# A change to a kernel

A Trainium2 kernel in raw Bass for eight cores. Each change is traced through the code before it is run; then its result is given, and at the end why.

## The inputs

From the reference program:

~~~python
kernel_name = 'mk_xattn_ffn_d2_seqx_r8_b441b2'
~~~

The reference program's inputs, by name, type and shape, before any split over the cores:

~~~text
x: float32 [16, 64, 512]
ctx_4096: float32 [16, 64, 512]
pos_BxS2: int32 [16, 64]
mask_BxSxS2_ik0: int32 [16, 64, 64]
L0_xattn_Wq: float32 [512, 4096]
L0_xattn_Wk: float32 [512, 1024]
L0_xattn_Wv: float32 [512, 1024]
L0_xattn_Wo: float32 [4096, 512]
L0_ffn_w_gate: float32 [256, 512]
L0_ffn_s_wgate: float32 [256]
L0_ffn_w_up: float32 [256, 512]
L0_ffn_s_wup: float32 [256]
L0_ffn_w_down: float32 [512, 256]
L0_ffn_s_wdown: float32 [512]
L0_ffn_inv_gate: float32 [512]
L0_ffn_inv_up: float32 [512]
L0_ffn_inv_inter: float32 [256]
L1_xattn_Wq: float32 [1536, 512]
L1_xattn_Wk: float32 [384, 512]
L1_xattn_Wv: float32 [384, 512]
L1_xattn_Wo: float32 [512, 1536]
L1_ffn_gate: float32 [8, 16]
L1_ffn_kernel: float32 [512, 512]
L1_ffn_bias: float32 [512]
L1_ffn_lora_A: float32 [16, 32, 512]
L1_ffn_lora_B: float32 [16, 512, 32]
L1_ffn_lora_A_shared: float32 [32, 512]
L1_ffn_lora_B_shared: float32 [512, 32]
~~~

## The kernel

This version passes the check below. Parts that the changes do not touch are left out, as marked.

~~~python
from contextlib import ExitStack
import concourse.bass as bass
from concourse import mybir
P = 128
F32 = mybir.dt.float32
F32R = mybir.dt.float32r
BF16 = mybir.dt.bfloat16
I32 = mybir.dt.int32
U32 = mybir.dt.uint32
ALU = mybir.AluOpType
ACT = mybir.ActivationFunctionType
AX = mybir.AxisListType.X
CORES = 8
B, S, E = 16, 64, 512
NB = B // CORES
KE = E // P
# ... lines 17 to 22 left out
NLORA, RANK = 16, 32
HIDDEN = -1e18
LEFT, RIGHT = slice(0, E // 2), slice(E // 2, E)
D0, G0 = 128, 8
D1, G1 = 96, 4
HPG = 4
# ... lines 29 to 33 left out
GROUPS = G0 + G1
RAW_SLOTS, RING_SLOTS = 9, 3
UNITS_SPLIT = (0, 1, 2, 3, 4, 5, 6)
SECOND_SPLIT = ["KX", "r0", "VX", "r1", "r2", "r3"]
CHUNKS = [("K0", P, KE, E)]
OUT_LAG = 4
SIDE = ["V0", None, "K1", "V1"] + [f"o{_g}" for _g in range(G0)]
for _g in range(G0):
    _beside = [(SIDE[_g], P, KE, E)] if SIDE[_g] else []
    _query = [(f"q{_g}", P, KE, HPG * D0)]
    CHUNKS += _query + _beside if _g else _beside + _query
CHUNKS += [("o4", P, KE, E)]
CHUNKS += [("DN", P, INTER // P, E), ("o5", P, KE, E), ("o6", P, KE, E), ("GU", P, KE, 2 * INTER), ("o7", P, KE, E)]
CHUNKS += [("KX", P, KE, G1 * D1), ("VX", P, KE, G1 * D1)]
CHUNKS += [(f"r{_g}", P, KE, HPG * D1) for _g in range(G1)] + [("A", P, KE, E), ("B", P, KE, E)]
CHUNKS += [(f"p{_g}", P, THIRDS, E) for _g in range(G1)] + [("KN", P, KE, E)]
NAMES = [c[0] for c in CHUNKS]
# ... lines 51 to 57 stand in the diff
USED = [f"o{_u}" for _u in UNITS_SPLIT] + SECOND_SPLIT
# ... lines 59 to 65 stand in the diff
ROW_PARTS = [("inv_gate", E), ("inv_up", E), ("inv_inter", INTER), ("s_gate_up", 2 * INTER), ("s_down", E), ("bias", E)]
def row_at(part):
    at = 0
    for name, n in ROW_PARTS:
        if name == part:
            return at, n
        at += n
def need(eng, sem, value):
    if value > 0:
        eng.wait_ge(sem, value)
def build(nc, x, ctxT, pos, mask, table, rows, gcol, eye32, las, lbs, w, out):
    with ExitStack() as ctx:
# ... lines 78 to 81 left out
        def bank(name, n=1):
            return ctx.enter_context(nc.psum_tensor(name, [P, n, 512], F32))
        raw = sb("raw", [P, RAW_SLOTS, 2048])
        ring_h = sb("ring_h", [P, RING_SLOTS, 2048], F32R)
        ring_l = sb("ring_l", [P, RING_SLOTS, 2048], F32R)
        kept = sb("kept", [P, 2, KE * G1 * D1])
        ctx_f = sb("ctx_f", [P, KE, P])
        x_f = sb("x_f", [P, KE, P])
        xres = sb("xres", [P, E])
        xn = sb("xn", [P, E])
# ... lines 92 to 95 left out
        ident = sb("ident", [P, P])
# ... lines 97 to 107 left out
        q_int = sb("q_int", [P, 2, KE, P], F32R)
        ae = sb("ae", [P, KE, 2 * RANK])
        be = sb("be", [P, E])
        ax = sb("ax", [P, P])
        gates = sb("gates", [P, NLORA * RANK // P])
        eyes = sb("eyes", [P, RANK])
# ... lines 114 to 117 left out
        rstd = sb("rstd", [P, 1])
# ... lines 119 to 130 left out
        ps_t = bank("ps_t")[:, 0, :]
        ps_s = bank("ps_s")[:, 0, :]
        ps_p = bank("ps_p")[:, 0, :]
        ps_a = bank("ps_a", 2)
        ps_y = bank("ps_y")[:, 0, :]
        raw_loaded = [[sem(f"raw_loaded{i}_{h}") for h in range(2)] for i in range(RAW_SLOTS)]
        k0_loaded = [sem(f"k0_loaded{k}") for k in range(KE)]
        kept_loaded = [[sem(f"kept_loaded{i}_{h}") for h in range(2)] for i in range(len(KEPT))]
        s = {n: sem(n) for n in [
            "ctx_loaded", "x_loaded", "pos_loaded", "mask_loaded", "rope_loaded", "lora_loaded", "stored",
            "raw_used", "down_used", "w_scaled", "w_hi", "w_lo",
# ... lines 142 to 149 stand in the diff
        r_loaded = {n: sem(f"{n}_loaded") for n, _ in ROW_PARTS}
        taken = [s["proj_taken0"], s["proj_taken1"]]
        gate_xs, up_xs = sm[:, 0, :], sm[:, 1, :]
        xb = xn[:, 0:E // 2].bitcast(BF16)
# ... lines 154 to 160 stand in the diff
        k0T = kT[:, :].rearrange("p (g n) -> p g n", g=G0)
        k1T = kT[:, :].rearrange("p (g c n) -> p g c n", g=G1, c=2)
        def v1(t):
            return t[:, 0:NB * G1 * D1].rearrange("p (b n) -> p b n", b=NB)
        def raw_view(name):
            rows_, blocks, cols = SHAPE[name]
            at = kept[:, KEPT.index(name), :] if name in KEPT else raw[:, RAWS.index(name) % RAW_SLOTS, :]
            return at[0:rows_, 0:blocks * cols].rearrange("p (k n) -> p k n", k=blocks)
        def parts(name):
            rows_, blocks, cols = SHAPE[name]
            both = (t[0:rows_, SPLIT.index(name) % RING_SLOTS, 0:blocks * cols] for t in (ring_h, ring_l))
            return tuple(t.rearrange("p (k n) -> p k n", k=blocks) for t in both)
        def used(name):
            if name == "GU":
                return f["up_mm"], 1
            if name == "DN":
                return f["down"], 2
            if name in USED:
                return s["ring_used"], USED.index(name) + 1
            return s["raw_used"], WHOLE.index(name) + 1
# ... lines 181 to 183 left out
        def halves_done(name, h):
            return 2 * SPLIT.index(name) + h + 1
        def split_done(eng, name):
            eng.wait_ge(s["w_lo"], halves_done(name, 1))
        def proj(name, cols=512):
            return ps_proj[:, PROJ.index(name) % 2, 0:cols]
        def proj_free(eng, name):
            n = PROJ.index(name)
            need(eng, taken[n % 2], n // 2)
        def proj_ready(name):
            if name in ("KX", "VX"):
                return s["proj_ready"], ("KX", "VX").index(name) + 1
            return used({"KL": "KX", "VL": "VX"}.get(name, name))
        def proj_out(name):
            n = PROJ.index(name)
# ... lines 199 to 201 left out
        def staged_free(eng, name):
            n = STAGED.index(name)
            if n >= 2:
                last = STAGED[n - 2]
                if last in ROTATED:
                    eng.wait_ge(s["rotated"], ROTATED.index(last) + 1)
                else:
                    eng.wait_ge(s["turn_ready"], TURNS.index(last) + 1)
        def scores_bank(u):
            return proj(f"r{G1 - 2}") if u == GROUPS - 1 else ps_s
        def x_halves():
            return [t[:, 0:E // 2].rearrange("p (k n) -> p k n", k=KE // 2) for t in (ps_t, ps_a[:, 1, :])]
# ... lines 214 to 221 stand in the diff
        def load_weight(sp, name):
            for h in range(2):
                if name in KEPT:
                    sp.dma_start(half(raw_view(name), h), half(w[name], h)).then_inc(kept_loaded[KEPT.index(name)][h], 16)
                    continue
                n = RAWS.index(name)
                if n >= RAW_SLOTS and h == 0:
                    last = RAWS[n - RAW_SLOTS]
                    if last in WHOLE:
                        sp.wait_ge(s["raw_used"], WHOLE.index(last) + 1)
                    elif last in FOLDED:
                        sp.wait_ge(s["fold_mm"], FOLDED.index(last) + 1)
                    else:
                        split_done(sp, last)
                sp.dma_start(half(raw_view(name), h), half(w[name], h)).then_inc(raw_loaded[n % RAW_SLOTS][h], 16)
        def loaded(name, h):
            if name in KEPT:
                return kept_loaded[KEPT.index(name)][h], 16
            n = RAWS.index(name)
            return raw_loaded[n % RAW_SLOTS][h], 16 * (n // RAW_SLOTS + (n % RAW_SLOTS != 0))
        @block.sync
        def _(sp):
            sp.dma_start(pos_raw[:, :], pos).then_inc(s["pos_loaded"], 16)
            sp.dma_start(ctx_f[:, :, :], ctxT).then_inc(s["ctx_loaded"], 16)
            for k in range(KE):
                sp.dma_start(raw_view("K0")[:, k, :], w["K0"][:, k, :]).then_inc(k0_loaded[k], 16)
            sp.dma_start(xres[:, :], x).then_inc(s["x_loaded"], 16)
            for h in range(2):
                sp.dma_start(mask_raw[64 * h:64 * h + 64, :], mask).then_inc(s["mask_loaded"], 16)
            for name in NAMES[1:]:
                load_weight(sp, name)
                for part in {"q7": ["s_down"], "VX": ["inv_gate", "inv_up", "inv_inter", "s_gate_up"], "p3": ["bias"]}.get(name, []):
                    at, n = row_at(part)
                    sp.dma_start(row[part][:, :], rows[at:at + n].partition_broadcast(P)).then_inc(r_loaded[part], 16)
                if name == "B":
                    for dst, src in [(gates[:, :], gcol), (eyes[:, :], eye32), (be[RANK:2 * RANK, :], lbs),
                                     (ae[:, :, RANK:2 * RANK], las.rearrange("p (k n) -> p k n", k=KE))]:
                        sp.dma_start(dst, src).then_inc(s["lora_loaded"], 16)
            for n, (_, cc) in enumerate(out_parts()):
                sp.wait_ge(s["out_ready"], n + 1)
                sp.dma_start(out[:, cc], xres[:, cc]).then_inc(s["stored"], 16)
            sp.wait_ge(s["stored"], 16 * OUT_PARTS)
        def pe_whole(pe, job, name, src, which=(0, 1)):
            w_ = raw_view(name)
            n = SHAPE[name][2]
            for h in which:
                if h == 0:
                    proj_free(pe, job)
                pe.wait_ge(*loaded(name, h))
                for k in (2 * h, 2 * h + 1):
                    last = pe.matmul(proj(job, n), src[:, k, :], w_[:, k, :], start=k == 0, stop=k == KE - 1)
            if 1 in which:
                last.then_inc(s["raw_used"] if job in WHOLE else s["proj_ready"], 1)
        def pe_split(pe, job, name, which=(0, 1)):
            wh, wl = parts(name)
            n = SHAPE[name][2]
            for h in which:
                if h == 0:
                    proj_free(pe, job)
# ... lines 281 to 292 stand in the diff
            w_ = raw_view(name)
            for h in which:
                if h == 0:
                    proj_free(pe, name)
                if name != "K0":
                    pe.wait_ge(*loaded(name, h))
                for k in (2 * h, 2 * h + 1):
                    if name == "K0":
                        pe.wait_ge(k0_loaded[k], 16)
                    for i in range(HPG):
                        last = pe.matmul(proj(name)[:, i * P:i * P + P], w_[:, k, i * P:i * P + P], src[:, k, :],
# ... lines 304 to 306 left out
        def pe_turn(pe, name, pieces):
            n = TURNS.index(name)
            need(pe, s["turn_taken"], n)
            pe.wait_ge(s["ident_ready"], 1)
            for i, src in enumerate(pieces):
                last = pe.transpose(ps_t[0:src.shape[1], i * P:i * P + P], src, ident[:, :])
# ... lines 313 to 316 left out
        def pe_turn_x(pe, name, n):
            if name != "x0":
                need(pe, s["turn_taken"], TURNS.index(name))
            pe.wait_ge(s["ident_ready"], 1)
            for h, ps in enumerate(x_halves()):
                if name == "x2" and h:
                    pe.wait_ge(s["x_centred"], 1)
                else:
                    pe.wait_ge(s["x_normed"], {"x0": 1, "x2": 3, "x3": 4}[name] + h)
                for i in range(KE // 2):
                    k = KE // 2 * h + i
                    last = pe.transpose(ps[:, i, :], xn[:, k * P:k * P + P], ident[:, :])
                last.then_inc(s["x0_turned"] if name == "x0" else s["turn_ready"] if h else s["x_half"], 1)
        def x_copied(eng, n, h):
            if n == 1:
                eng.wait_ge(s["x_copied_act"], h + 1)
            else:
                eng.wait_ge(*((s["x_copied_act"], n + 1) if h else (s["x_copied"], n - 1)))
        def pe_scores(pe, u):
# ... lines 336 to 343 left out
            else:
                pe.wait_ge(s["turn_taken"], TURNS.index(f"r{u - G0}") + 1)
                pe.wait_ge(*(proj_out(f"r{G1 - 2}") if u == GROUPS - 1 else (s["exps"], 4 * u)))
# ... lines 347 to 358 left out
        def pe_attend(pe, u):
# ... lines 360 to 373 left out
            last.then_inc(s["attn"], 1)
        def out_weights(u):
            return f"o{u}" if u < G0 else f"p{u - G0}"
        def pe_output(pe, u, blocks=range(HPG)):
            name = out_weights(u)
            n = SHAPE[name][1]
            pe.wait_ge(s["at_taken"], u + 1)
            need(pe, s["at_taken_dve"], u - G0 + 1)
            if name in SPLIT:
                wh, wl = parts(name)
                for k in blocks:
                    pe.wait_ge(s["w_lo"], halves_done(name, k // 2))
                    pe.matmul(ps_y, at_h[:, u % 3, k, :], wh[:, k, :], start=False, stop=False)
                    pe.matmul(ps_y, at_h[:, u % 3, k, :], wl[:, k, :], start=False, stop=False)
                pe.wait_ge(s["at_lo"], u + 1)
                for k in blocks:
                    last = pe.matmul(ps_y, at_l[:, u % 3, k, :], wh[:, k, :], start=False, stop=u == G0 - 1 and k == n - 1)
                if n - 1 in blocks:
                    last.then_inc(s["ring_used"], 1)
                return
            for k in blocks:
                if k >= n:
                    continue
                if k % 2 == 0:
                    pe.wait_ge(*loaded(name, k // 2))
                last = pe.matmul(ps_y, at[:, u % 2, k, :], raw_view(name)[:, k, :], start=False, stop=u in (G0 - 1, GROUPS - 1) and k == n - 1)
# ... lines 400 to 408 left out
        def pe_fold(pe, name):
            n = FOLDED.index(name)
            if n == 0:
                pe.wait_ge(s["lora_loaded"], 64)
                pe.wait_ge(s["turn_taken"], TURNS.index("r3") + 1)
            need(pe, s["fold_taken"], n)
            pe.wait_ge(s["folded"], n + 1)
            if n:
                last = pe.matmul(ps_t[0:RANK, :], eyes[:, :], raw_view(name)[:, 0, :], start=True, stop=True)
            else:
# ... lines 419 to 424 stand in the diff
                if m == 0 and k % (KE // 2) == 0:
                    pe.wait_ge(f["qT_gate_ok"], k // (KE // 2) + 1)
                pe.matmul(ps_a[:, m, 0:INTER], q_int[:, m, k, :], high[:, k, cc], start=k == 0, stop=False)
                last = pe.matmul(ps_a[:, m, 0:INTER], q_int[:, m, k, :], low[:, k, cc], start=False, stop=k == KE - 1)
            return last
        def pe_warm(pe, n, ps=ps_p):
            for _ in range(n):
                pe.matmul(ps[:, 0:P], ident[:, :], ident[:, :], start=True, stop=True)
        def pe_warm_after(pe, ps, *steps):
# ... lines 434 to 436 left out
        def pe_residual(pe):
            pe.matmul(ps_y, ident[:, :], xres[:, :], start=True, stop=False)
        @block.tensor
        def _(pe):
# ... lines 441 to 446 left out
            for i in range(2):
                last = pe.transpose(ps_s[:, i * P:i * P + P], rope[:, i * D0:i * D0 + D0], ident[:, :])
# ... lines 449 to 453 left out
            x_copied(pe, 1, 1)
            pe_heads(pe, "q0", x_f)
            pe_heads(pe, "q1", x_f)
            pe_scores(pe, 0)
            for i in range(2, G0):
                pe_heads(pe, f"q{i}", x_f, (0,))
                if i > 2:
                    pe_scores(pe, i - 1)
                pe_heads(pe, f"q{i}", x_f, (1,))
# ... lines 463 to 493 left out
            pe.wait_ge(s["turn_taken"], TURNS.index("KX") + 1)
# ... lines 495 to 514 left out
            pe.wait_ge(s["turn_taken"], TURNS.index("inter") + 1)
            for n, (dst, cc) in enumerate(out_parts(ps_p)):
                for k in range(INTER // P):
                    pe.matmul(dst, iqT_int[:, k, :], dn_h[:, k, cc], start=k == 0, stop=False)
                    last = pe.matmul(dst, iqT_int[:, k, :], dn_l[:, k, cc], start=False, stop=k == INTER // P - 1)
                last.then_inc(f["down"], 1)
            pe_warm(pe, 4, ps_a[:, 0, :])
            pe.wait_ge(s["x_added"], 2)
            pe_residual(pe)
            pe_turn_x(pe, "x2", 2)
            pe_split(pe, "KL", "KX")
            pe_split(pe, "r0", "r0")
            pe_turn_staged(pe, "KL", D1)
            pe_split(pe, "VL", "VX", (0,))
            pe_turn_staged(pe, "r0", D1)
            pe_split(pe, "VL", "VX", (1,))
            pe_scores(pe, G0)
            pe_split(pe, "r1", "r1")
            pe_split(pe, "r2", "r2", (0,))
            pe_turn_staged(pe, "r1", D1)
            pe_split(pe, "r2", "r2", (1,))
            pe_scores(pe, G0 + 1)
            pe_probsT(pe, G0)
            pe_turn_staged(pe, "r2", D1)
            pe_split(pe, "r3", "r3", (0,))
            pe_attend(pe, G0)
            pe_split(pe, "r3", "r3", (1,))
            pe_scores(pe, G0 + 2)
            pe_turn_staged(pe, "r3", D1)
# ... lines 544 to 553 left out
            pe_output(pe, G0 + 1, (2,))
            pe_probsT(pe, G0 + 3)
            pe_output(pe, G0 + 2, (0, 1))
            pe_attend(pe, G0 + 3)
            pe_output(pe, G0 + 2, (2,))
            pe_fold(pe, "B")
            pe_output(pe, G0 + 3)
            pe_warm(pe, WARM_LAST)
            pe.wait_ge(s["fold_taken"], 2)
# ... lines 563 to 593 stand in the diff
            else:
                act.wait_ge(*loaded(name, h))
            n = SPLIT.index(name)
            if n >= RING_SLOTS:
                act.wait_ge(*used(SPLIT[n - RING_SLOTS]))
            act.activation(half(parts(name)[0], h), half(raw_view(name), h), ACT.Copy).then_inc(s["w_hi"], 1)
        def act_x_copy(act):
            for h, ps in enumerate(x_halves()):
                act.wait_ge(s["x0_turned"], h + 1)
# ... lines 603 to 610 stand in the diff
        def act_v0(act, i):
            act.wait_ge(*proj_ready(f"V{i}"))
            act.activation(v[:, 512 * i:512 * i + 512], proj(f"V{i}"), ACT.Copy).then_inc(taken[PROJ.index(f"V{i}") % 2], 1)
        def act_qT(act, u):
            name, dim = f"r{u - G0}", D1
            act.wait_ge(s["turn_ready"], TURNS.index(name) + 1)
            need(act, s["scores"], u - 1)
            act.activation(qT[0:dim, u % 2, :].rearrange("p (b h q) -> p h b q", b=NB, h=HPG),
                           ps_t[0:dim, :].rearrange("p (h b q) -> p h b q", b=NB, h=HPG), ACT.Copy).then_inc(s["turn_taken"], 1)
        def act_exp(act, u, which=range(4)):
# ... lines 621 to 625 left out
            for i in which:
                dst = sm[:, u % 2, i * n:i * n + n]
                act.activation(dst, dst if u < G0 else scores_bank(u)[:, i * n:i * n + n], ACT.Exp, bias=negmax[:, u % 2, i:i + 1],
                               accum_out=sums[:, u % 2, i:i + 1]).then_inc(s["exps"], 1)
        def act_pT(act, u):
            n = 256 if u < G0 else 512
            act.wait_ge(s["probsT"], u + 1)
            need(act, s["attn"], u)
            act.activation(pT[:, 0:n], ps_p[:, 0:n], ACT.Copy).then_inc(s["pT_taken"], 1)
        def attn_ends(u, b):
            if u < G0:
                dst = at_h[:, u % 3, :, :] if u in UNITS_SPLIT else at[:, u % 2, :, :]
                return [(dst.rearrange("p h (b q) -> p b h q", b=NB),
                         ps_a[:, :, 0:256].rearrange("p b (h q) -> p b h q", h=HPG))]
            dst = at[:, u % 2, :, S * b:S * b + S]
            src = ps_a[:, b, 0:256].rearrange("p (h q) -> p h q", h=HPG)
            n = P - D1
            return [(dst[0:D1, 0:THIRDS, :], src[0:D1, 0:THIRDS, :])] + \
                   [(dst[D1:P, i, :], src[n * i:n * i + n, THIRDS, :]) for i in range(THIRDS)]
        def attn_free(eng, u):
            if u in UNITS_SPLIT and u >= 3:
                eng.wait_ge(*used(out_weights(u - 3)))
            elif u >= G0 + 1:
                eng.wait_ge(*used(out_weights(u - 2)))
        def act_attn(act, u):
            act.wait_ge(s["attn"], u + 1)
            attn_free(act, u)
            for dst, src in attn_ends(u, 0):
                last = act.activation(dst, src, ACT.Copy)
            last.then_inc(s["at_taken"], 1)
        def act_k1T(act, name, src):
            act.wait_ge(s["turn_ready"], TURNS.index(name) + 1)
            act.wait_ge(s["scores"], G0)
            act.activation(k1T[0:D1, :, src, :], ps_t[0:D1, :].rearrange("p (g n) -> p g n", g=G1), ACT.Copy)\
               .then_inc(s["turn_taken"], 1)
# ... lines 661 to 663 left out
        def act_v1(act, job, src):
            act.wait_ge(*proj_ready(job))
            act.wait_ge(s["attn"], G0)
            if job == "VL":
                act.wait_ge(s["ln_rstd"], 3)
            for dst, ps, scale in v1_ends(job, src, v):
                last = act.activation(dst, ps, ACT.Copy, scale=scale if job == "VL" else 1.0)
            last.then_inc(taken[PROJ.index(job) % 2], 1)
        def act_keys(act, name):
            act.wait_ge(*proj_ready(name))
            staged_free(act, name)
            if name == "KL":
                act.wait_ge(s["ln_rstd"], 3)
            act.activation(staged_at(name)[:, 0:G1 * D1], proj(name, G1 * D1), ACT.Copy, scale=rstd[:, :] if name == "KL" else 1.0)\
               .then_inc(taken[PROJ.index(name) % 2], 1)
        @block.scalar
        def _(act):
            act.wait_ge(s["rope_turned"], 1)
            act.activation(ropeT[:, :, :], ps_s[:, 0:2 * P].rearrange("p (c n) -> p c n", c=2), ACT.Copy).then_inc(s["rope_ready"], 1)
# ... lines 683 to 705 left out
            for name in ("GU", "DN", "KX"):
# ... lines 707 to 710 left out
            act.wait_ge(s["ln_rstd"], 2)
            act.activation(xb[:, RIGHT], centred[:, RIGHT], ACT.Copy, scale=rstd[:, :]).then_inc(f["xb_act"], 1)
            act_keys(act, "KX")
            act_k1T(act, "KX", 0)
            act.activation(xres[:, :], ps_y, ACT.Copy).then_inc(f["residual"], 1)
            act.wait_ge(f["rscale"], 1)
            act.activation(up_xs, up_xs, ACT.Copy, scale=rscale[:, 1:2], bias=ROUND).then_inc(f["q_up"], 1)
            for h, ps in enumerate(gate_halves()):
                act.wait_ge(f["qT_gate"], h + 1)
                act.activation(q_int[:, 0, KE // 2 * h:KE // 2 * h + KE // 2, :], ps, ACT.Copy, bias=-ROUND).then_inc(f["qT_gate_ok"], 1)
# ... lines 721 to 723 left out
            for h in range(2):
                act_hi(act, "r0", h)
            act.wait_ge(s["turn_ready"], TURNS.index("inter") + 1)
            act.activation(iqT_int, ps_t[:, 0:INTER].rearrange("p (k n) -> p k n", k=INTER // P), ACT.Copy, bias=-ROUND)\
               .then_inc(s["turn_taken"], 1)
            act_v1(act, "VX", 0)
            for h in range(2):
                act_hi(act, "VX", h)
            act_centre(act)
            act_x(act, "x2")
            act_keys(act, "KL")
            act_hi(act, "r1", 0)
            act_hi(act, "r1", 1)
            act_k1T(act, "KL", 1)
            act_hi(act, "r2", 0)
            act_qT(act, G0)
            act_hi(act, "r2", 1)
            act_v1(act, "VL", 1)
            act_hi(act, "r3", 0)
            act_hi(act, "r3", 1)
            act_exp(act, G0)
            act_qT(act, G0 + 1)
            act_pT(act, G0)
# ... lines 747 to 768 stand in the diff
        def half_lo(eng, name, h):
            eng.wait_ge(s["w_hi"], halves_done(name, h))
            ph, pl = parts(name)
            return sub_lo(eng, half(pl, h), half(raw_view(name), h), half(ph, h))
        def dve_lo(dve, name, *which):
            for h in which:
                half_lo(dve, name, h).then_inc(s["w_lo"], 1)
        def dve_norm(dve, n, beside=()):
            src = ps_y if n in (2, 4) else xres
            if n == 3:
                dve.wait_ge(s["ln_stats"], 4)
                dve.bn_aggr(mv[:, :], stats[:, :, :]).then_inc(s["ln_aggr"], 1)
            else:
                dve.bn_stats(stats[:, 0, :], src[:, :]).then_inc(s["ln_stats"], 1)
                dve.wait_ge(s["ln_stats"], {1: 1, 2: 2, 4: 5}[n])
                dve.bn_aggr(mv[:, :], stats[:, 0, :]).then_inc(s["ln_aggr"], 1)
            dve.wait_ge(s["ln_aggr"], n)
            for cc in {3: (LEFT,), 4: (LEFT, RIGHT)}.get(n, ()):
                dve.tensor_scalar(xn[:, cc], src[:, cc], mv[:, 0:1], None, ALU.subtract).then_inc(s["x_normed"], 1)
            dve.tensor_scalar(veps[:, :], mv[:, 1:2], EPS, None, ALU.add).then_inc(s["ln_veps"], 1)
            for work in beside:
                work()
            if n >= 3:
                return
            if n == 2:
                dve.tensor_scalar(centred, src[:, :], mv[:, 0:1], None, ALU.subtract).then_inc(f["centred"], 1)
                dve.wait_ge(f["centred"], 1)
                dve.wait_ge(s["ln_rstd"], 2)
                dve.tensor_scalar(xb[:, LEFT], centred[:, LEFT], rstd[:, :], None, ALU.mult).then_inc(f["xb"], 1)
                return
# ... lines 799 to 820 stand in the diff
            n = STAGED.index(name)
            half_d = D0 // 2
            if name == "K0":
                dve.wait_ge(s["rope_ready"], 1)
            dve.wait_ge(*proj_ready(name))
            staged_free(dve, name)
            dve.tensor_tensor(heads(staged_at(name)), heads(proj(name)), ropeT[:, 0, :].unsqueeze(1).to_broadcast([P, HPG, P]), ALU.mult)
            for i in range(2):
                to, of = slice(half_d * i, half_d * i + half_d), slice(half_d - half_d * i, D0 - half_d * i)
                last = dve.tensor_tensor(heads(sines[to, n % 2, :]), heads(proj(name)[of, :]),
                                         ropeT[to, 1, :].unsqueeze(1).to_broadcast([half_d, HPG, P]), ALU.mult)
            last.then_inc(taken[PROJ.index(name) % 2], 1)
        def dve_mask(dve):
            dve.wait_ge(s["mask_loaded"], 32)
            dve.tensor_scalar(mask_add[:, :], mask_raw[:, :], 0.0, HIDDEN, ALU.is_equal, ALU.mult).then_inc(s["mask_ready"], 1)
            dve.wait_ge(s["mask_ready"], 1)
        def dve_max(dve, u):
            dve.wait_ge(s["scores"], u + 1)
            if u < G0:
                need(dve, s["probsT"], u - 1)
                v = sm[:, u % 2, 0:256].rearrange("p (a n) -> p a n", a=2)
                dve.scalar_tensor_tensor(v, ps_s[:, 0:256].rearrange("p (a n) -> p a n", a=2), SCALE0,
                                         mask_add[:, :].unsqueeze(1).to_broadcast([P, 2, NB * S]), ALU.mult, ALU.add)\
# ... lines 844 to 846 left out
            src = sm[:, u % 2, 0:256] if u < G0 else scores_bank(u)
            dve.tensor_reduce(negmax[:, u % 2, :], src.rearrange("p (a n) -> p a n", a=4), AX, ALU.max, negate=True).then_inc(s["rowmax"], 1)
# ... lines 849 to 852 left out
        def dve_rows_lo(dve, u):
            dve.wait_ge(s["at_taken"], u + 1)
            lo, hi = (t[:, u % 3, :, :].rearrange("p h (b q) -> p b h q", b=NB) for t in (at_l, at_h))
            sub_lo(dve, lo, ps_a[:, :, 0:256].rearrange("p b (h q) -> p b h q", h=HPG), hi).then_inc(s["at_lo"], 1)
        def dve_attn(dve, u):
            dve.wait_ge(s["attn"], u + 1)
            attn_free(dve, u)
            for dst, src in attn_ends(u, 1):
                last = dve.tensor_copy(dst, src)
            last.then_inc(s["at_taken_dve"], 1)
        def dve_query(dve, i):
            name = f"r{i}"
            dve.wait_ge(*proj_ready(name))
            dve.wait_ge(s["ln_rstd"], 3)
            staged_free(dve, name)
            dve.tensor_scalar(staged_at(name)[:, 0:HPG * D1], proj(name, HPG * D1), rstd[:, :], SCALE1, ALU.mult, ALU.mult)\
               .then_inc(taken[PROJ.index(name) % 2], 1)
        def dve_position(dve):
# ... lines 871 to 873 left out
            dve.tensor_scalar(pos_f[:, 1:2], pos_f[:, 0:1], 0.0, float(MAX_POS), ALU.is_lt, ALU.mult).then_inc(s["pos_step"], 1)
            dve.wait_ge(s["pos_step"], 2)
            dve.tensor_tensor(pos_f[:, 0:1], pos_f[:, 0:1], pos_f[:, 1:2], ALU.add).then_inc(s["pos_step"], 1)
            dve.wait_ge(s["pos_step"], 3)
            dve.tensor_scalar(pos_at[:, :], pos_f[:, 0:1], 0.0, float(MAX_POS - 1), ALU.max, ALU.min).then_inc(s["pos_step"], 1)
        def dve_scales(dve, at, n):
            dve.wait_ge(f["amax"], at.stop)
            dve.tensor_scalar(qscale[:, at], amax[:, at], 1.0 / QMAX, 1e-8, ALU.mult, ALU.max).then_inc(f["scale"], 1)
            dve.wait_ge(f["scale"], n)
            dve.reciprocal(rscale[:, at], qscale[:, at]).then_inc(f["rscale"], 1)
            dve.wait_ge(f["rscale"], n)
        def dve_feed_forward(dve):
# ... lines 886 to 888 left out
            dve.tensor_tensor(gate_xs, xb, row["inv_gate"][:, :], ALU.mult).then_inc(f["xs_gate"], 1)
# ... lines 890 to 894 left out
            for h in range(2):
                v = gate_xs[:, E // 2 * h:E // 2 * h + E // 2]
                dve.tensor_scalar(v, v, rscale[:, 0:1], ROUND, ALU.mult, ALU.add).then_inc(f["q_gate"], 1)
            dve.wait_ge(f["qT_up"], 1)
            dve.tensor_scalar(q_int[:, 1, :, :], ps_t.rearrange("p (k n) -> p k n", k=KE), -ROUND, None, ALU.add).then_inc(f["qT_up_ok"], 1)
            dve.wait_ge(f["gate_mm"], 1)
            dve.wait_ge(r_loaded["s_gate_up"], 16)
            dve.scalar_tensor_tensor(g_out, ps_a[:, 0, 0:INTER], qscale[:, 0:1], row["s_gate_up"][:, 0:INTER], ALU.mult, ALU.mult).then_inc(f["gate"], 1)
            dve.wait_ge(f["gate"], 1)
            dve.tensor_tensor(gs_out, g_out, row["s_gate_up"][:, INTER:2 * INTER], ALU.mult).then_inc(f["gate_s"], 1)
            dve.wait_ge(f["up_mm"], 1)
            dve.wait_ge(f["gate_s"], 1)
            dve.scalar_tensor_tensor(u_out, ps_a[:, 1, 0:INTER], qscale[:, 1:2], gs_out, ALU.mult, ALU.mult).then_inc(f["up"], 1)
            dve.wait_ge(f["up"], 1)
            dve.wait_ge(f["sigmoid"], 1)
            dve.tensor_tensor(i_out, u_out, e_out, ALU.mult).then_inc(f["inter"], 1)
# ... lines 911 to 916 left out
            dve.tensor_tensor(xi, inter_b, row["inv_inter"][:, :], ALU.mult).then_inc(f["xs_inter"], 1)
# ... lines 918 to 920 left out
            dve.tensor_scalar(xi, xi, rscale[:, 2:3], ROUND, ALU.mult, ALU.add).then_inc(f["iq"], 1)
            dve_lo(dve, "r0", 0, 1)
            dve.wait_ge(f["residual"], 1)
            for n, (src, cc) in enumerate(out_parts(ps_p)):
                dve.wait_ge(f["down"], n + 1)
                dve.scalar_tensor_tensor(xres[:, cc], src, qscale[:, 2:3], xres[:, cc], ALU.mult, ALU.add).then_inc(s["x_added"], 1)
                dve.wait_ge(s["x_added"], n + 1)
                dve.bn_stats(stats[:, n, :], xres[:, cc]).then_inc(s["ln_stats"], 1)
        @block.vector
        def _(dve):
            dve.memset(mhalf[:, :], -0.5).then_inc(s["mhalf_set"], 1)
            dve_position(dve)
            for padded in (be, ax):
                dve.memset(padded[2 * RANK:P, :], 0.0).then_inc(s["pad_zero"], 1)
# ... lines 935 to 955 left out
            dve_lo(dve, "o5", 0)
            dve_rinv(dve, G0 - 1)
            dve_lo(dve, "o5", 1)
            dve_rows_lo(dve, G0 - 2)
            dve_lo(dve, "o6", 0, 1)
            dve_lo(dve, "GU", 0, 1)
            dve_lo(dve, "DN", 0, 1)
            dve_lo(dve, "KX", 0, 1)
            dve.wait_ge(*used("o7"))
# ... lines 965 to 971 stand in the diff
            dve_lo(dve, "r1", 1)
            dve_lo(dve, "r2", 0, 1)
            dve_max(dve, G0)
            dve_lo(dve, "r3", 0)
            dve_query(dve, 1)
            dve_lo(dve, "r3", 1)
            dve_rinv(dve, G0)
            dve_query(dve, 2)
            dve_max(dve, G0 + 1)
            dve_rinv(dve, G0 + 1)
# ... lines 982 to 1002 stand in the diff
            pool.tensor_tensor(rstd[:, :], veps[:, :], mhalf[:, :], ALU.pow).then_inc(s["ln_rstd"], 1)
        def pool_rotate(pool, name):
            pool.wait_ge(*proj_out(name))
            n = STAGED.index(name)
            if name[0] == "q":
                u = int(name[1:])
                need(pool, s["scores"], u - 1)
                dst = qT[:, u % 2, :].rearrange("p (b h q) -> p h b q", b=NB, h=HPG)
                cosines, sines_ = (t[:, n % 2, :].rearrange("p (h b q) -> p h b q", b=NB, h=HPG) for t in (staged, sines))
            else:
                at = int(name[1:])
                dst = k0T[:, HPG * at:HPG * at + HPG, :]
                cosines, sines_ = (t[:, n % 2, :].rearrange("p (h n) -> p h n", h=HPG) for t in (staged, sines))
            pool.tensor_tensor(dst, cosines, sines_, ALU.add).then_inc(s["rotated"], 1)
        def pool_scale(pool, name, h, scales):
            pool.wait_ge(r_loaded["s_down"], 16)
            pool.wait_ge(*loaded(name, h))
            v = half(raw_view(name), h)
            pool.tensor_tensor(v, v, scales[:, :].unsqueeze(1).to_broadcast([P, v.shape[1], v.shape[2]]), ALU.mult).then_inc(s["w_scaled"], 1)
        def pool_weigh(pool, name, c):
            pool.wait_ge(s["lora_loaded"], 64)
            pool.wait_ge(*loaded(name, c // (KE // 2)))
            t = raw_view(name)[:, c, :]
            pool.tensor_scalar(t, t, gates[:, c:c + 1], None, ALU.mult).then_inc(s["weighted"], 1)
        def pool_sum(pool, name):
            n = FOLDED.index(name)
            t = raw_view(name)
            pool.wait_ge(s["weighted"], 6 * n + 4)
            pool.tensor_tensor(t[:, 0, :], t[:, 0, :], t[:, 2, :], ALU.add).then_inc(s["weighted"], 1)
            pool.tensor_tensor(t[:, 1, :], t[:, 1, :], t[:, 3, :], ALU.add).then_inc(s["weighted"], 1)
            pool.wait_ge(s["weighted"], 6 * n + 6)
            pool.tensor_tensor(t[:, 0, :], t[:, 0, :], t[:, 1, :], ALU.add).then_inc(s["folded"], 1)
        def pool_probs(pool, u):
# ... lines 1036 to 1038 left out
            pool.tensor_tensor(v, v, rinv[:, u % 2, :].unsqueeze(2).to_broadcast([P, 4, n]), ALU.mult).then_inc(s["probs"], 1)
        @block.gpsimd
        def _(pool):
            pool.memset(ident[:, :], 0.0).then_inc(s["ident_zero"], 1)
            pool.wait_ge(s["ident_zero"], 1)
            pool.affine_select(out=ident[:, :], in_=ident[:, :], compare_op=ALU.not_equal, fill=1.0, base=0,
# ... lines 1045 to 1064 left out
            for cc, done in ((LEFT, f["xb"]), (RIGHT, f["xb_act"])):
                pool.wait_ge(done, 1)
                pool.wait_ge(r_loaded["inv_up"], 16)
                pool.tensor_tensor(up_xs[:, cc], xb[:, cc], row["inv_up"][:, cc], ALU.mult).then_inc(f["xs_up"], 1)
# ... lines 1069 to 1082 left out
def kernel(x, ctx_4096, pos_BxS2, mask_BxSxS2_ik0, L0_xattn_Wq, L0_xattn_Wk, L0_xattn_Wv, L0_xattn_Wo, L0_ffn_w_gate,
# ... lines 1084 to 1122 left out
    for core in range(CORES):
# ... lines 1124 to 1139 left out
~~~

## The check

Each version is built for the chip and then run in the instruction-level simulator with its race detector on. The run must end, and the outputs must be finite and agree with the reference within bounds. A version can fail by a data race, a semaphore race, a deadlock, NaN or inf, wrong values, a read of memory that it has not written, or a refusal by the build. The simulator fills memory that was never written with NaN and refuses most reads of bytes that still belong to an earlier tile.

## Change 1, to the kernel above

~~~diff
--- before.py
+++ after.py
@@ -51,7 +51,7 @@
 SHAPE = {c[0]: c[1:] for c in CHUNKS}
 WHOLE = ["K0", "V0", "q0", "q1", "q2", "K1", "q3", "V1"] + [f"q{_g}" for _g in range(OUT_LAG, G0)]
 WHOLE += [f"o{_u}" for _u in range(G0) if _u not in UNITS_SPLIT]
-WHOLE += [f"p{_g}" for _g in range(G1)] + ["KN"]
+WHOLE += [f"p{_g}" for _g in range(G1)]
 KEPT = ["KX", "VX"]
 RAWS = [n for n in NAMES if n not in KEPT]
 SPLIT = [f"o{_u}" for _u in UNITS_SPLIT] + ["GU", "DN"] + SECOND_SPLIT
@@ -59,7 +59,7 @@
 FOLDED = ["A", "B"]
 PARTS = [(n, h) for n in SPLIT for h in range(2)]
 KEYS_QUERIES = ["K0", "q0", "q1", "q2", "K1"] + [f"q{g}" for g in range(3, G0)]
-PROJ = [n for n in WHOLE if n[0] in "KVq" and n != "KN"] + ["KX", "VX", "KL", "r0", "VL", "r1", "r2", "r3"]
+PROJ = [n for n in WHOLE if n[0] in "KVq"] + ["KX", "VX", "KL", "r0", "VL", "r1", "r2", "r3"]
 TURNS = ["KX", "inter", "x2", "KL", "r0", "r1", "r2", "r3", "x3"]
 ROTATED = KEYS_QUERIES
 STAGED = KEYS_QUERIES + ["KX", "KL", "r0", "r1", "r2", "r3"]
@@ -142,8 +142,8 @@
             "ident_zero", "pad_zero", "ident_ready", "mhalf_set", "pos_step", "mask_ready", "rope_turned", "rope_ready", "x0_turned", "x_copied",
             "x_copied_act", "proj_ready", "proj_taken0", "proj_taken1", "rotated", "x_half", "turn_ready", "turn_taken",
             "scores", "scores_taken", "rowmax", "exps", "rinv", "probs", "probsT", "pT_taken",
-            "attn", "at_lo", "x2_lo", "ring_used", "at_taken", "at_taken_dve", "x_added", "ln_stats", "ln_aggr", "ln_veps", "ln_rstd", "x_normed", "x_centred",
-            "weighted", "folded", "fold_mm", "fold_taken", "ax", "ax_copied", "x_biased", "y_final", "out_ready"]}
+            "attn", "at_lo", "rows_lo", "ring_used", "at_taken", "at_taken_dve", "x_added", "ln_stats", "ln_aggr", "ln_veps", "ln_rstd", "x_normed", "x_centred",
+            "weighted", "folded", "fold_mm", "fold_taken", "kernel_hi", "kernel_lo", "ae_hi", "ae_lo", "ax_copied", "ax_turned", "adapted", "y_added", "x_biased", "y_final", "out_ready"]}
         f = {n: sem(f"ffn_{n}") for n in [
             "centred", "xb", "xb_act", "xs_gate", "xs_up", "amax", "scale", "rscale", "q_gate", "q_up", "qT_gate", "qT_up",
             "qT_gate_ok", "qT_up_ok", "gate_mm", "up_mm", "residual", "gate", "gate_s", "up", "sigmoid", "inter", "clipped", "xs_inter", "iq", "down"]}
@@ -154,7 +154,8 @@
         g_out, u_out = sines[:, 0, 0:INTER], sines[:, 0, INTER:2 * INTER]
         e_out, i_out = sines[:, 1, 0:INTER], sines[:, 1, INTER:2 * INTER]
         gs_out = xn[:, E // 2:E]
-        x2_h, x2_l = q_int[:, 0, :, :], q_int[:, 1, :, :]
+        rows_h, rows_l = q_int[:, 0, :, :], q_int[:, 1, :, :]
+        ax_rows = xn[:, 0:2 * RANK]
         centred = sines[:, 1, :]
         inter_b = mask_add[:, 0:INTER // 2].bitcast(BF16)
         iqT_int = iq_int[:, :].rearrange("p (k n) -> p k n", k=INTER // P)
@@ -214,8 +215,15 @@
         def gate_halves():
             return [t[:, 0:E // 2].rearrange("p (k n) -> p k n", k=KE // 2) for t in (ps_p, ps_s)]
         def out_parts(other=ps_y):
-            n = E // 2 if other is not ps_y else E * 3 // 4
-            return [(ps_s[:, 0:n], slice(0, n)), (other[:, 0:E - n], slice(n, E))]
+            n = E // 2
+            return [(ps_s[:, 0:n], LEFT), (other[:, 0:n], RIGHT)]
+        def adapter_parts():
+            return [(ps_t[:, 0:E // 2], LEFT), (ps_a[:, 0, 0:E // 2], RIGHT)]
+        def kernel_parts(m):
+            n = E // 2 + (2 * RANK if m == 0 else 0)
+            return [t[:, m, 0:KE * n].rearrange("p (k n) -> p k n", k=KE) for t in (ring_h, ring_l)]
+        def kernel_place(eng, m):
+            eng.wait_ge(*used(SPLIT[len(SPLIT) - RING_SLOTS + m]))
         def factor_A():
             return ps_t[:, 0:KE * RANK].rearrange("p (k n) -> p k n", k=KE)
         block = ctx.enter_context(nc.Block())
@@ -281,12 +289,12 @@
                 pe.wait_ge(*((s["x_copied_act"], 3) if h else (s["x_copied"], 1)))
                 pe.wait_ge(s["w_lo"], halves_done(name, h))
                 for k in (2 * h, 2 * h + 1):
-                    pe.matmul(proj(job, n), x2_h[:, k, :], wh[:, k, :], start=k == 0, stop=False)
-                    pe.matmul(proj(job, n), x2_h[:, k, :], wl[:, k, :], start=False, stop=False)
+                    pe.matmul(proj(job, n), rows_h[:, k, :], wh[:, k, :], start=k == 0, stop=False)
+                    pe.matmul(proj(job, n), rows_h[:, k, :], wl[:, k, :], start=False, stop=False)
             for h in which:
-                pe.wait_ge(s["x2_lo"], h + 1)
+                pe.wait_ge(s["rows_lo"], h + 1)
                 for k in (2 * h, 2 * h + 1):
-                    last = pe.matmul(proj(job, n), x2_l[:, k, :], wh[:, k, :], start=False, stop=k == KE - 1)
+                    last = pe.matmul(proj(job, n), rows_l[:, k, :], wh[:, k, :], start=False, stop=k == KE - 1)
             if 1 in which:
                 last.then_inc(s["ring_used"], 1)
         def pe_heads(pe, name, src, which=(0, 1)):
@@ -419,6 +427,20 @@
                 for k in range(KE):
                     last = pe.matmul(ps_t[:, k * RANK:k * RANK + RANK], raw_view(name)[:, 0, k * P:k * P + P], eyes[:, :], start=True, stop=True)
             last.then_inc(s["fold_mm"], 1)
+        def pe_kernel_high(pe, m, dst):
+            high, low = kernel_parts(m)
+            pe.wait_ge(s["kernel_lo"], m + 1)
+            for k in range(KE):
+                if k % (KE // 2) == 0:
+                    x_copied(pe, 3, k // (KE // 2))
+                pe.matmul(dst, rows_h[:, k, :], high[:, k, :], start=k == 0, stop=False)
+                pe.matmul(dst, rows_h[:, k, :], low[:, k, :], start=False, stop=False)
+        def pe_kernel_low(pe, m, dst):
+            high, _ = kernel_parts(m)
+            for k in range(KE):
+                pe.wait_ge(s["rows_lo"], 3 + k // (KE // 2))
+                last = pe.matmul(dst, rows_l[:, k, :], high[:, k, :], start=False, stop=k == KE - 1)
+            return last
         def pe_gate_up(pe, m, high, low):
             cc = slice(INTER * m, INTER * m + INTER)
             for k in range(KE):
@@ -563,31 +585,19 @@
             pe.wait_ge(s["pad_zero"], 2)
             pe.wait_ge(s["lora_loaded"], 64)
             pe_turn_x(pe, "x3", 3)
-            halves = out_parts()
-            def adapt(k):
-                return pe.matmul(ps_p[0:2 * RANK, 0:P], ae[:, k, :], x_f[:, k, :], start=k == 0, stop=k == KE - 1)
-            def kernel(n, ks):
-                dst, cc = halves[n]
-                for k in ks:
-                    if n == 0 and k % (KE // 2) == 0:
-                        pe.wait_ge(*loaded("KN", k // (KE // 2)))
-                    pe.matmul(dst, x_f[:, k, :], raw_view("KN")[:, k, cc], start=k == 0, stop=False)
-            def lora_out(n):
-                dst, cc = halves[n]
-                pe.matmul(dst, ax[:, :], be[:, cc], start=False, stop=True).then_inc(s["y_final"], 1)
-            x_copied(pe, 3, 0)
-            adapt(0)
-            adapt(1)
-            kernel(0, (0, 1))
-            x_copied(pe, 3, 1)
-            adapt(2)
-            adapt(3).then_inc(s["ax"], 1)
-            kernel(0, (2, 3))
+            pe.wait_ge(s["ae_lo"], 1)
+            dst = ps_s[:, 0:E // 2 + 2 * RANK]
+            pe_kernel_high(pe, 0, dst)
+            pe_kernel_low(pe, 0, dst).then_inc(s["y_final"], 1)
+            pe.wait_ge(s["x_biased"], 1)
+            dst = ps_y[:, 0:E // 2]
+            pe_kernel_high(pe, 1, dst)
             pe.wait_ge(s["ax_copied"], 1)
-            lora_out(0)
-            pe.wait_ge(s["x_biased"], 1)
-            kernel(1, range(KE))
-            lora_out(1)
+            pe.transpose(ps_p[0:2 * RANK, 0:P], ax_rows, ident[:, :]).then_inc(s["ax_turned"], 1)
+            pe_kernel_low(pe, 1, dst).then_inc(s["y_final"], 1)
+            pe.wait_ge(s["ax_copied"], 2)
+            for dst, cc in adapter_parts():
+                pe.matmul(dst, ax[:, :], be[:, cc], start=True, stop=True).then_inc(s["adapted"], 1)
         def act_hi(act, name, h):
             if name == "DN":
                 act.wait_ge(s["w_scaled"], h + 1)
@@ -603,8 +613,19 @@
                 act.activation(x_f[:, KE // 2 * h:KE // 2 * h + KE // 2, :], ps, ACT.Copy).then_inc(s["x_copied_act"], 1)
         def act_x(act, name):
             act.wait_ge(s["turn_ready"], TURNS.index(name) + 1)
-            act.activation((x2_h if name == "x2" else x_f)[:, KE // 2:KE, :], x_halves()[1], ACT.Copy,
-                           scale=-1.0 if name == "x2" else 1.0).then_inc(s["x_copied_act"], 1)
+            act.activation(rows_h[:, KE // 2:KE, :], x_halves()[1], ACT.Copy, scale=-1.0 if name == "x2" else 1.0).then_inc(s["x_copied_act"], 1)
+        def act_kernel_hi(act, m):
+            for h in range(2):
+                act.wait_ge(*loaded("KN", h))
+            kernel_place(act, m)
+            act.activation(kernel_parts(m)[0][:, :, 0:E // 2], raw_view("KN")[:, :, (LEFT, RIGHT)[m]], ACT.Copy).then_inc(s["kernel_hi"], 1)
+        def act_factor_A(act):
+            act.wait_ge(s["fold_mm"], 1)
+            act.activation(ae[:, :, 0:RANK], factor_A(), ACT.Copy).then_inc(s["fold_taken"], 1)
+            act.wait_ge(s["fold_taken"], 1)
+            act.wait_ge(s["lora_loaded"], 64)
+            kernel_place(act, 0)
+            act.activation(kernel_parts(0)[0][:, :, E // 2:], ae[:, :, :], ACT.Copy).then_inc(s["ae_hi"], 1)
         def act_centre(act):
             act.wait_ge(s["ln_aggr"], 3)
             act.activation(xn[:, RIGHT], xres[:, RIGHT], ACT.Identity, bias=mv[:, 0:1], scale=-1.0).then_inc(s["x_centred"], 1)
@@ -747,22 +768,25 @@
             act_qT(act, G0 + 2)
             act_exp(act, G0 + 1)
             act_attn(act, G0)
+            act_kernel_hi(act, 0)
             act_qT(act, G0 + 3)
             act_pT(act, G0 + 1)
             act_exp(act, G0 + 2)
+            act_kernel_hi(act, 1)
             act_attn(act, G0 + 1)
             act_exp(act, G0 + 3, (0, 1))
             act_pT(act, G0 + 2)
             act_exp(act, G0 + 3, (2, 3))
             act_attn(act, G0 + 2)
-            act.wait_ge(s["fold_mm"], 1)
-            act.activation(ae[:, :, 0:RANK], factor_A(), ACT.Copy).then_inc(s["fold_taken"], 1)
+            act_factor_A(act)
             act_pT(act, G0 + 3)
             act_attn(act, G0 + 3)
             act.wait_ge(s["fold_mm"], 2)
             act.activation(be[0:RANK, :], ps_t[0:RANK, :], ACT.Copy).then_inc(s["fold_taken"], 1)
             act_x(act, "x3")
-            act.wait_ge(s["ax"], 1)
+            act.wait_ge(s["y_final"], 1)
+            act.activation(ax_rows, ps_s[:, E // 2:E // 2 + 2 * RANK], ACT.Copy).then_inc(s["ax_copied"], 1)
+            act.wait_ge(s["ax_turned"], 1)
             act.activation(ax[0:2 * RANK, :], ps_p[0:2 * RANK, 0:P], ACT.Copy).then_inc(s["ax_copied"], 1)
         def sub_lo(eng, dst, src, hi):
             return eng.tensor_tensor(dst, src, hi.bitcast(F32), ALU.subtract)
@@ -799,22 +823,26 @@
             dve.wait_ge(s["ln_rstd"], n)
             for cc in (LEFT, RIGHT):
                 dve.tensor_scalar(xn[:, cc], src[:, cc], mv[:, 0:1], rstd[:, :], ALU.subtract, ALU.mult).then_inc(s["x_normed"], 1)
-        def dve_x2(dve):
+        def dve_rows(dve, n):
             left, right = slice(0, KE // 2), slice(KE // 2, KE)
-            dve.wait_ge(s["x_half"], 1)
-            dve.tensor_copy(x2_h[:, left, :], x_halves()[0]).then_inc(s["x_copied"], 1)
-            dve.wait_ge(s["x_copied"], 1)
-            sub_lo(dve, x2_l[:, left, :], x_halves()[0], x2_h[:, left, :]).then_inc(s["x2_lo"], 1)
-            dve.wait_ge(s["x_copied_act"], 3)
-            dve.scalar_tensor_tensor(x2_l[:, right, :], x_halves()[1], -1.0, x2_h[:, right, :].bitcast(F32), ALU.mult, ALU.subtract).then_inc(s["x2_lo"], 1)
-            dve.wait_ge(s["x2_lo"], 2)
+            at_left, at_right = x_halves()
+            dve.wait_ge(s["x_half"], n - 1)
+            dve.tensor_copy(rows_h[:, left, :], at_left).then_inc(s["x_copied"], 1)
+            dve.wait_ge(s["x_copied"], n - 1)
+            sub_lo(dve, rows_l[:, left, :], at_left, rows_h[:, left, :]).then_inc(s["rows_lo"], 1)
+            dve.wait_ge(s["x_copied_act"], n + 1)
+            dve.scalar_tensor_tensor(rows_l[:, right, :], at_right, -1.0 if n == 2 else 1.0, rows_h[:, right, :].bitcast(F32), ALU.mult, ALU.subtract)\
+               .then_inc(s["rows_lo"], 1)
+            dve.wait_ge(s["rows_lo"], 2 * (n - 1))
             dve.engine_nop().then_inc(s["turn_taken"], 1)
-        def dve_x3(dve):
-            dve.wait_ge(s["x_half"], 2)
-            dve.tensor_copy(x_f[:, 0:KE // 2, :], x_halves()[0]).then_inc(s["x_copied"], 1)
-            dve.wait_ge(s["x_copied_act"], 4)
-            dve.wait_ge(s["x_copied"], 2)
-            dve.engine_nop().then_inc(s["turn_taken"], 1)
+        def dve_kernel_lo(dve, m):
+            dve.wait_ge(s["kernel_hi"], m + 1)
+            high, low = (t[:, :, 0:E // 2] for t in kernel_parts(m))
+            sub_lo(dve, low, raw_view("KN")[:, :, (LEFT, RIGHT)[m]], high).then_inc(s["kernel_lo"], 1)
+        def dve_factor_lo(dve):
+            dve.wait_ge(s["ae_hi"], 1)
+            high, low = (t[:, :, E // 2:] for t in kernel_parts(0))
+            sub_lo(dve, low, ae[:, :, :], high).then_inc(s["ae_lo"], 1)
         def heads(ap):
             return ap.rearrange("p (h n) -> p h n", h=HPG)
         def dve_rope(dve, name):
@@ -965,7 +993,7 @@
             dve_norm(dve, 2)
             dve_feed_forward(dve)
             dve_norm(dve, 3)
-            dve_x2(dve)
+            dve_rows(dve, 2)
             dve_lo(dve, "VX", 0, 1)
             dve_lo(dve, "r1", 0)
             dve_query(dve, 0)
@@ -982,21 +1010,28 @@
             dve_attn(dve, G0)
             dve_query(dve, 3)
             dve_max(dve, G0 + 2)
+            dve_kernel_lo(dve, 0)
             dve_rinv(dve, G0 + 2)
             dve_max(dve, G0 + 3)
             dve_attn(dve, G0 + 1)
+            dve_kernel_lo(dve, 1)
             dve_rinv(dve, G0 + 3)
             dve_attn(dve, G0 + 2)
+            dve_factor_lo(dve)
             dve_attn(dve, G0 + 3)
             dve.wait_ge(s["raw_used"], WHOLE.index("p3") + 1)
             dve_norm(dve, 4)
-            dve_x3(dve)
+            dve_rows(dve, 3)
             dve.wait_ge(r_loaded["bias"], 16)
             dve.tensor_tensor(xres[:, :], ps_y, row["bias"][:, :], ALU.add).then_inc(s["x_biased"], 1)
             dve.wait_ge(s["x_biased"], 1)
             dve.wait_ge(s["ln_rstd"], 4)
             for n, (src, cc) in enumerate(out_parts()):
                 dve.wait_ge(s["y_final"], n + 1)
+                dve.scalar_tensor_tensor(xres[:, cc], src, rstd[:, :], xres[:, cc], ALU.mult, ALU.add).then_inc(s["y_added"], 1)
+            for n, (src, cc) in enumerate(adapter_parts()):
+                dve.wait_ge(s["adapted"], n + 1)
+                dve.wait_ge(s["y_added"], n + 1)
                 dve.scalar_tensor_tensor(xres[:, cc], src, rstd[:, :], xres[:, cc], ALU.mult, ALU.add).then_inc(s["out_ready"], 1)
         def pool_root(pool, n):
             pool.wait_ge(s["ln_veps"], n)
~~~

### Trace

1. Hunks, in order.
   - `WHOLE` loses `KN`, and `PROJ` drops its `n != "KN"` filter.
   - Semaphores: `x2_lo` becomes `rows_lo` and `ax` goes. New are `kernel_hi`, `kernel_lo`, `ae_hi`, `ae_lo`, `ax_turned`, `adapted`, `y_added`.
   - `rows_h`/`rows_l` name `q_int`; `ax_rows` is `xn[:, 0:64]`.
   - `out_parts` splits at 256 (`ps_s`, `ps_y`). `adapter_parts` uses `ps_t` and `ps_a` bank 0. `kernel_parts(m)` uses ring slot m.
   - PE gains `pe_kernel_high`/`pe_kernel_low` and a new tail with a transpose into `ps_p`.
   - ACT gains `act_kernel_hi`, `act_factor_A` and an `ax_rows` copy.
   - DVE gains `dve_rows`, `dve_kernel_lo`, `dve_factor_lo` and two more output additions.

2. Does `KN` load under the right count? In `RAWS`, r0 is 22, r1 23, A 26, p0 28, p3 31 and KN 32. Its slot is 32 % 9 = 5, after K1, q7 and r1. `loaded` asks for 16*(3+1) = 64, the fourth load. SP waits for `split_done` of `RAWS[23]` = r1. No later load needs `used("KN")`. `PROJ` keeps the same contents, since the dropped `n != "KN"` only excluded KN, which `WHOLE` has lost.

3. Ring slots. `SPLIT` is o0..o6, GU, DN, KX, r0, VX, r1, r2, r3: 15 entries. `kernel_place(0)` takes `SPLIT[12]` = r1, slot 0, `ring_used` >= 11. `kernel_place(1)` takes r2, slot 1, value 12. r3 holds slot 2, untouched. Widths: m=0 needs 4*320 = 1280 and m=1 needs 1024, both within 2048. DVE writes `ring_l` only after `kernel_hi`, itself behind `ring_used`, so PE's reads of the old low parts are finished.

4. Can the new ACT and DVE blocks deadlock? `act_kernel_hi(0)` follows `act_attn(G0)`. That implies `attn` >= 9, and PE issues `pe_attend(G0)` after the second half of r2, so 11 and 12 are already reached. KN's load needs `w_lo` of r1, issued long before. DVE waits in `dve_kernel_lo(0)` after `dve_max(G0+2)`. The scores that max needs wait for exps 40, which ACT gives in `act_exp(G0+1)` before `act_kernel_hi(0)`. `act_exp(G0+2)` needs no DVE work later than the max already issued. `dve_kernel_lo(1)` waits behind that exp and no later DVE work.

5. `act_factor_A`: the ACT write of `ae[:, :, 0:RANK]` increments `fold_taken`, and ACT waits for it before reading `ae`. `lora_loaded` >= 64 covers the DMA half. `dve_factor_lo` waits for `ae_hi`. The fold's exact PE position is in omitted lines, but it precedes fold B and the printed tail, and ACT already blocked on it here. Columns 256:320 of high and low are therefore written before PE passes `ae_lo` >= 1.

6. Row counts. `x_half` is 1 after x2 and 2 after x3, matching n-1. `x_copied` is 1 then 2. `x_copied_act` is 2 after x0, 3 after x2 and 4 after x3, matching n+1. `rows_lo` reaches 2, then 3 and 4, and PE waits for 3 + k//2. Overwriting `q_int` for x3 follows PE's transposes, which follow the last split matmul in PE order. The x2 sign on the right half is still -1, and 1 for x3.

7. PE tail, m=0: `ps_s[:, 0:320]` fits one bank. k=0 starts the group; the low pass stops it at k=3 with `y_final` = 1. Earlier readers of `ps_s` (max and exp of G0+2) come before `ae_hi` on ACT. m=1: `ps_y` is overwritten only after `x_biased`. The transpose goes to `ps_p`, another bank, so the open `ps_y` group keeps its bits.

8. Is `ax_rows` safe over `xn`? PE's x3 transposes read `xn[:, 0:128]` earlier. MATMULs complete in order, and ACT waits for `y_final` >= 1. PE reads it after `ax_copied` >= 1, then ACT waits for `ax_turned` before filling `ax[0:64]`. Rows 64:128 were zeroed, covered by `pad_zero` 2. The [128,64] to [64,128] transpose has the right shape.

9. Adapter banks. PE writes `ps_t` after `rows_lo` >= 4 and `ax_copied` >= 2. DVE's left reads of `ps_t` are finished by `rows_lo` = 4. `ps_a` bank 0 was last read in `act_attn(G0+3)`, before `fold_taken` 2. Writing bank 0 of `ps_a` while DVE reads `ps_t` touches different banks.

10. Output: the first additions raise `y_added` to 1 and 2. The second additions wait for `adapted` and `y_added` >= n+1 and raise `out_ready`. SP stores LEFT then RIGHT, the same ranges. Both contributions carry rstd, so the arithmetic stands.

11. Who reads `ps_s` after `y_final` = 1? ACT: `act.wait_ge(s["y_final"], 1)`, then Copy from `ps_s[:, E // 2:E // 2 + 2 * RANK]`. DVE: `dve.wait_ge(s["y_final"], n + 1)` with n=0, then `scalar_tensor_tensor` from `ps_s[:, 0:256]`. Is one ordered after the other? DVE's other waits are `x_biased` and `ln_rstd`, neither from this ACT copy. ACT waits for nothing from `y_added`. `ax_copied` goes to PE and reaches DVE only through `y_final` 2 and `adapted`, after its first read.

12. Both accesses are reads of disjoint columns, so no byte is contested. But both columns lie in one 2 KiB bank and all four quadrants. The Trainium skill's PSUM page states that a ScalarE read with a VectorE read of one bank and quadrant collides, disjoint columns included, with wrong data and an error. The removed code had ACT read `ps_p` and DVE read `ps_s`, so the collision is new. DVE has usually finished its x3 and bias work by then, since PE's low pass needs `rows_lo` 4, so both probably start together.

13. Weighing: slots, counts, shapes and the deadlock paths close. The one open place is the unordered ACT and DVE read pair on bank `ps_s`, released by the same increment. Whether the detector reports a pair of reads is the remaining doubt; if it does not, nothing else found would fail. The forecast is a PSUM bank conflict, with moderate confidence.

Verdict before the run: it fails with a data race (chance of passing: 46 in 100).

### Result

The version failed with a data race.

~~~text
PsumBankConflict: PSUM bank conflict (core 0): Activation READ(ps_s) and the earlier DVE READ(ps_s) both use PSUM bank 3, partitions 0-31, and nothing orders them: the earlier instruction is DVE instruction #180 and engine Activation is only synchronized with DVE instructions through #177.
Prior Instruction I-1806 : DVE TensorScalarPtr wait:S[y_final]>=1 out=[dt.float32@xres_set:[[512, 128], [1, 256]]] in=[dt.float32@ps_s_set:[[512, 128], [1, 256]], dt.float32@rstd_set:[[1, 128], [1, 1]], dt.float32@xres_set:[[512, 128], [1, 256]]] op0=AluOpType.mult reverse0=False op1=AluOpType.add reverse1=False apply_transpose=False is_tensor_scalar_addr=False is_scalar_tensor_tensor=True is_tensor_tensor_scan=False negate_second_output=False  update:S[y_added]++1
Current Instruction I-1425 : ACT Activation wait:S[y_final]>=1 out=[dt.float32@xn_set:[[512, 128], [1, 64]]] in=[dt.float32@ps_s_set+256:[[512, 128], [1, 64]], 0, 1, 0] func=ActivationFunctionType.Copy  update:S[ax_copied]++1
~~~

## Trying a fix

Steps 11 and 12 found it: DVE instruction #180 (I-1806, ps_s columns 0:256) and Activation's I-1425 (from column 256) share bank 3 behind y_final>=1, while Activation knows DVE only through #177. DVE must wait for the copy's ax_copied increment.

~~~diff
--- before.py
+++ after.py
@@ -1027,4 +1027,5 @@
             dve.wait_ge(s["x_biased"], 1)
             dve.wait_ge(s["ln_rstd"], 4)
+            dve.wait_ge(s["ax_copied"], 1)
             for n, (src, cc) in enumerate(out_parts()):
                 dve.wait_ge(s["y_final"], n + 1)
~~~

The first `ax_copied` increment completes with ACT's read of `ps_s`, so DVE's read must follow it. ACT reaches that copy after `y_final` 1, which needs only DVE work issued before the new wait, so no cycle arises. The second increment follows the first on ACT and is safe. The other tail banks appear ordered. What remains is a fault that the first one hid, such as a value outside its bound or a race resting on left-out lines. Chance of passing: 87 in 100.

The patched version passed the check.

The run confirms that ACT's copy and DVE's left addition are now ordered and that the check finds no other fault behind the first; the patched version was not run on a chip. The wait cures the fault and adds no more order than the shared bank requires. It gives up the overlap of the two reads. The alternative, ACT waiting for `y_added` 1 before its copy, would put the adapter path behind DVE's addition.

## Why change 1 failed

The deciding rule is the one on the Trainium skill's PSUM page: two engines may not access one bank and quadrant at once, and two reads of disjoint columns count too. Before the change separate banks protected these lines, since ACT read `ps_p` and DVE read `ps_s`. On a chip, where the reads overlap, that page gives wrong read data and an error status. No run shows this kernel on a chip.

The trace in hindsight. The forecast was right, and by the true cause. Steps 11 and 12 decided it. The doubt in step 13, whether a pair of reads is reported, is settled by the message, and the patched version bears out that step's view that nothing else found would fail the check. One inference is not supported: step 12 says DVE has usually finished its "x3 and bias work by then, since PE's low pass needs `rows_lo` 4". In `dve_rows` that increment comes before the `engine_nop` and before the bias `tensor_tensor`, so it says nothing of the bias. The finding does not need it. Step 5 rested partly on a left-out fold position. The slot 5, the load count 64, the 15 `SPLIT` entries and `ring_used` 11 and 12 recount correctly.

To carry over. When a change packs a second result into a PSUM bank and another engine reads it, check that two readers that touch the same 32-partition quadrant are ordered with each other and not only behind the matmul, even where both only read and their columns are disjoint.
